# A change to a kernel

A Trainium2 kernel in raw Bass. Each change is traced through the code before it is run; then its result is given, and at the end why.

## The inputs

From the reference program:

~~~python
kernel_name = 'mk_xattn_ffn_d1_seqx_r2_a4c3f5'
~~~

The reference program's inputs, by name, type and shape:

~~~text
x: float32 [16, 256, 512]
ctx_768: float32 [16, 256, 384]
L0_xattn_ln1_g: float32 [512]
L0_xattn_ln1_b: float32 [512]
L0_xattn_ln2_g: float32 [384]
L0_xattn_ln2_b: float32 [384]
L0_xattn_Wq: float32 [512, 512]
L0_xattn_bq: float32 [512]
L0_xattn_Wk: float32 [384, 512]
L0_xattn_bk: float32 [512]
L0_xattn_Wv: float32 [384, 512]
L0_xattn_bv: float32 [512]
L0_xattn_Wo: float32 [512, 512]
L0_xattn_bo: float32 [512]
L0_ffn_fast_b: float32 [16, 16]
L0_ffn_w_fc: float32 [2048, 512]
L0_ffn_w_proj: float32 [512, 2048]
L0_ffn_u: float32 [2048, 16]
L0_ffn_v: float32 [16, 512]
L0_ffn_gate: float32 []
~~~

## The kernel

This version passes the check below. Parts that the changes do not touch are left out, as marked.

~~~python
from contextlib import ExitStack
import concourse.bass as bass
from concourse import mybir
P = 128
ALU = mybir.AluOpType
ACT = mybir.ActivationFunctionType
F32 = mybir.dt.float32
F32R = mybir.dt.float32r
BF16 = mybir.dt.bfloat16
AX_X = mybir.AxisListType.X
HI, LO = 0, 1
EPS = 1e-5
TILES = 4
TOK = TILES * P
NFF = 16
PIECES = 2 * NFF
DVE_STORES = (3,)
ATTENTION = ([("n1T", t) for t in range(4)] + [("n2T", t) for t in range(4)]
             + [("t", 0), ("t", 1), ("t", 2), ("s", 0), ("s", 1), ("s", 2), ("pT", 0), ("s", 3), ("pT", 1),
                ("w", 0), ("w", 1), ("w", 2), ("a", 0), ("a", 1), ("a", 2), ("a", 3)])
BODY = [("x", 0), ("x", 1), ("x", 2), ("x", 3), ("L", 0)] + ATTENTION
def unit_list(b):
    return ATTENTION if isinstance(b, int) and b < 0 else BODY
def units_before(b, kept):
    if isinstance(b, int) and b < 0:
        return 0
    return b * sum(map(kept, BODY)) + sum(map(kept, ATTENTION))
def count(b, unit, kept=lambda u: True):
    seq = unit_list(b)
    return units_before(b, kept) + sum(map(kept, seq[:seq.index(unit) + 1]))
def on_act(unit):
    return unit[0] != "a"
def n_full(b, unit):
    return count(b, unit)
def n_act(b, unit):
    return count(b, unit, on_act)
def n_dve(b, unit):
    return count(b, unit)
def bank_of(b, unit):
    if unit == ("x", 2):
        return "H0"
    if unit == ("x", 3):
        return "H1"
    n = unit_list(b).index(unit)
    if unit_list(b) is ATTENTION and n >= 8:
        return ("G0", "H0", "G1", "H1")[n % 4]
    return f"G{(n if n < 4 else n + 1) % 2}"
def bank_before(b, unit):
    seq, bank = unit_list(b), bank_of(b, unit)
    for u in reversed(seq[:seq.index(unit)]):
        if bank_of(b, u) == bank:
            return b, u
    if isinstance(b, int) and b < 0:
        return None
    for u in reversed(unit_list(b - 1)):
        if bank_of(b - 1, u) == bank:
            return b - 1, u
BODY_TABLE = [
# ... lines 59 to 69 left out
]
def placed(engine, h):
    column = {"pe": 1, "act": 2, "dve": 3, "pool": 3}[engine]
    return [row[0] for row in BODY_TABLE if row[column] == h]
def body_steps(attention, leftover, engine):
    out = ["nX2", ("x", 0), "nX3", ("x", 1)] if engine == "dve" else [("x", 0), ("x", 1)]
    if leftover:
# ... lines 77 to 85 left out
    for j in range(NFF):
        out += [("up", j)]
        out += placed(engine, 2 * j) if attention else []
        out += [("sq", j), ("hi", j)]
        if j >= 2:
            out += [("down", j - 2)]
        out += placed(engine, 2 * j + 1) if attention else []
        out += [("lo", j)]
    return out
def piece_steps():
    out = [("abs", k) for k in range(4)] + [("scale", 0), ("sides", 0)] + [("abs", k) for k in (4, 5)]
    for j in range(PIECES + 3):
        if j % 4 == 3 and j // 4 + 1 < 8:
            out += [("scale", j // 4 + 1)]
        if j + 1 < PIECES:
            out += [("sides", j + 1)]
        if j < PIECES:
            out += [("tern", j)]
        if 1 <= j <= PIECES:
            out += [("turn", j - 1)]
        if j >= 3:
            out += [("store", j - 3)]
        if j < 2 or 3 <= j <= PIECES - 6:
            out += [("abs", j + 6 if j < 2 else j + 5)]
        if j == 18:
            out += ["uprep"]
        if j in (22, 23, 24, 25):
            out += [("ut", j - 22)]
        if j == 30:
            out += ["diag"]
        if j == 32:
            out += ["sprow"]
        if j == 34:
            out += ["sprow_out"]
    return out
def prologue_steps(engine):
    column = {"pe": 1, "act": 2, "dve": 3, "pool": 4}[engine]
    pieces = piece_steps()
    out, done = [], 0
    for row in PROLOGUE_TABLE:
        step = ("job", JOBS.index(row[0])) if row[0] in JOBS else row[0]
        out += pieces[done:row[column]] + [step]
        done = max(done, row[column])
    return out + pieces[done:]
PROLOGUE_TABLE = [
    (("wqT", 0), 0, 0, 1, 1), (("wqT", 1), 0, 0, 2, 2), (("wqT", 2), 0, 0, 2, 2), (("wqT", 3), 0, 0, 3, 4),
    ("b1rep", 2, 0, 3, 5), ("gainK", 2, 0, 3, 5), (("bq", 0), 8, 0, 3, 5), (("wkT", 0), 8, 2, 3, 6),
    (("wkT", 1), 8, 4, 7, 7), (("wkT", 2), 10, 7, 11, 9), ("xs01", 10, 8, 12, 9), ("xs23", 11, 15, 14, 12),
    (("M", 0), 12, 16, 14, 16), ("cs01", 12, 25, 15, 20), ("nx0", 12, 25, 20, 23), ("nx1", 12, 32, 28, 29),
    ("cs23", 18, 32, 31, 32), ("nc0", 21, 32, 31, 32), ("nc1", 26, 32, 39, 34), ("nc2", 31, 37, 42, 38),
    (("M", 1), 33, 39, 43, 40), (("M", 2), 35, 40, 46, 44), ("tb", 35, 40, 46, 45), ("nc3", 35, 40, 46, 53),
    (("n1T", 0), 35, 40, 46, 54), ("nx2", 35, 40, 46, 55), ("nx3", 35, 40, 46, 55), (("M", 3), 35, 40, 46, 55),
    (("n1T", 1), 35, 40, 46, 55), (("wvT", 0), 39, 41, 50, 62), (("n1T", 2), 39, 41, 50, 63),
    (("wvT", 1), 39, 45, 50, 65), (("n1T", 3), 42, 47, 51, 67), (("wvT", 2), 48, 48, 56, 67),
    (("bv", 0), 48, 55, 60, 75), (("wvo", 0), 63, 73, 74, 76), (("n2T", 0), 73, 85, 87, 94),
    (("n2T", 1), 79, 89, 94, 104), (("wvo", 1), 79, 92, 94, 107), (("n2T", 2), 96, 93, 99, 109),
    (("wvo", 2), 96, 93, 103, 124), (("n2T", 3), 102, 97, 111, 141), (("co", 0), 104, 101, 118, 141),
    (("fb", 0), 104, 112, 118, 141), (("t", 0), 117, 117, 122, 141), (("t", 1), 124, 126, 124, 141),
    (("t", 2), 125, 130, 130, 141), ("residual", 131, 133, 132, 143), (("s", 0), 133, 133, 133, 143),
    (("n2", 0), 133, 135, 139, 143), (("s", 1), 133, 140, 144, 143), (("n2", 1), 133, 141, 144, 143),
    (("s", 2), 133, 157, 149, 145), (("n2", 2), 135, 157, 155, 152), (("pT", 0), 143, 158, 160, 156),
    (("n2", 3), 159, 169, 167, 157), (("s", 3), 159, 171, 169, 168), (("pT", 1), 174, 179, 172, 179),
    (("w", 0), 176, 181, 182, 186), (("w", 1), 179, 192, 183, 196), (("w", 2), 197, 203, 199, 213),
    (("a", 0), 204, 209, 203, 216), (("a", 1), 204, 213, 207, 217), ("nX0", 208, 222, 213, 222),
    (("a", 2), 208, 227, 213, 237), ("nX1", 208, 227, 213, 237), (("a", 3), 220, 234, 227, 243),
]
JOBS = ([("wqT", c) for c in range(4)] + [("bq", 0)] + [("wkT", c) for c in range(3)]
        + [("M", c) for c in range(4)] + [("wvT", c) for c in range(3)] + [("bv", 0)]
        + [("wvo", c) for c in range(3)] + [("co", 0), ("fb", 0)])
def mk_xattn_ffn(nc, x, ctx_768, ln1_g, ln1_b, ln2_g, ln2_b, Wq, bq, Wk, bk, Wv, bv, Wo, bo,
                 fast_b, w_fc, w_proj, u, v, gate, out):
    NB, S, D = x.shape
    DC = ctx_768.shape[2]
    E = Wq.shape[1]
    HID = w_fc.shape[0]
    RK = fast_b.shape[0]
    KD, KC, KE = D // P, DC // P, E // P
    NG = NB * S // TOK
    assert S == 256 and D == 512 and E == 512 and HID == NFF * P and RK == 16 and NG == 8
    SM = float(E) ** -0.5
# ... lines 166 to 168 left out
    with ExitStack() as stack:
        def sb(name, shape, dt=F32, where=stack):
            return where.enter_context(nc.sbuf_tensor(name, shape, dt))
        def sem(name):
            return stack.enter_context(nc.semaphore(name))
        fcT = sb("fcT", [P, KD, HID], F32R)
        projT = sb("projT", [P, NFF, D], F32R)
        M = sb("M", [P, 2, KD, DC], F32R)
        Wvo = sb("Wvo", [P, 2, KC, D], F32R)
        uT = sb("uT", [P, HID], F32R)
        FB = sb("FB", [P, KD, P], F32R)
        ident = sb("ident", [P, P])
        identb = sb("identb", [P, P], BF16)
        sprow = sb("sprow", [P, D])
        crow = sb("crow", [P, D])
        bqrow = crow[:, :]
        tbias = sb("tbias", [P, KC])
        scf = sb("scf", [P, NFF])
        half = sb("half", [P, 2, 4])
        spc = sb("spc", [P, KD])
        asum = sb("asum", [P, 8, 4])
        psum4 = sb("proj_row_sums", [P, 4])
        urs = sb("urs", [P, NFF])
        g1c = sb("g1c", [P, KD])
        b1c = sb("b1c", [P, KD])
        g2c = sb("g2c", [P, KC])
# ... lines 195 to 221 left out
        setup = ExitStack()
        wring = sb("wring", [P, 2, 4, D], F32, setup)
        Wq_s = sb("Wq_s", [P, KD, E], F32, setup)
        Wk_s = sb("Wk_s", [P, KC, E], F32, setup)
        WqT = sb("WqT", [P, KE, D], F32, setup)
        WkT = sb("WkT", [P, KE, DC], F32, setup)
        Wv_s = sb("Wv_s", [P, KC, E], F32, setup)
        WvT = sb("WvT", [P, KE, DC], F32, setup)
        Wo_s = sb("Wo_s", [P, KE, D], F32, setup)
        tern = sb("tern", [P, 4, D], BF16, setup)
        unat = sb("unat", [P, NFF, 8, RK], F32, setup)
        ones = sb("ones", [P, P], F32, setup)
        bvrep = sb("bvrep", [P, KE, P], F32, setup)
        above = sb("above", [P, 2, D], BF16, setup)
        below = sb("below", [P, 2, D], BF16, setup)
        absj = sb("absj", [P, 2, D], BF16, setup)
        u_s = sb("u_s", [P, NFF, RK], F32, setup)
        fbT4 = sb("fbT4", [RK, 4, RK], F32, setup)
        uhi = sb("uhi", [P, NFF, RK], F32R, setup)
        setup.close()
        xnT = sb("xnT", [P, 2, KD, TOK], F32R)
        n1T = sb("n1T", [P, 2, KD, TOK], F32R)
        n2T = sb("n2T", [P, 2, KC, TOK], F32R)
        tT = sb("tT", [P, 2, KC, TOK], F32R)
        pT = sb("pT", [P, 2, 2, 2, S], F32R)
# ... lines 247 to 253 left out
        banks = {n: stack.enter_context(nc.psum_tensor(n, [P, 512], F32))
# ... lines 255 to 258 left out
        sides_made = sem("sides_made")
# ... lines 260 to 269 left out
        job_act = sem("job_act")
        job_dve = sem("job_dve")
        own = sem("dve_chain")
        pool_own = sem("pool_chain")
        abs_done = sem("abs_done")
        scales_made = sem("scales_made")
        tern_made = sem("tern_made")
        tern_turned = sem("tern_turned")
        act_stored, dve_stored = sem("pieces_stored_by_ScalarE"), sem("pieces_stored_by_VectorE")
        unat_made = sem("unat_made")
        ut_full = sem("ut_full")
        ut_stored = sem("ut_stored")
        diag_made = sem("diag_made")
# ... lines 283 to 303 left out
        def job_engines(n):
            kind = JOBS[n][0]
            if n < 2:
                return ("dve",)
            if kind == "wvT":
                return ("act",)
            if kind in ("wqT", "wkT"):
                return ("act",) if n % 2 == 0 else ("dve",)
            return ("act", "dve") if kind in ("M", "wvo", "fb") else ("dve",)
        def job_count(n, engine):
            return sum(engine in job_engines(i) for i in range(n + 1))
        def job_read(e, n):
            last = job_engines(n)[-1]
            e.wait_ge(job_act if last == "act" else job_dve, job_count(n, last))
        def run_bodies(e, steps, engine):
            steps(-1, prologue_steps(engine))
            steps(0, body_steps(True, False, engine))
            for b in range(1, NG - 1):
                steps(b, body_steps(True, True, engine))
            steps(NG - 1, body_steps(False, True, engine))
        block = stack.enter_context(nc.Block())
        FBp = FB[:, :, :].rearrange("p k (a h n) -> p k a h n", a=2, h=2)
        def fb_of(bank):
            return bank[:, 0:KD * 64].rearrange("p (k a n) -> p k a n", k=KD, a=2)
        def piece_place(j):
            if j < NFF:
                return fcT[:, :, j * P:(j + 1) * P]
            t, q = (j - NFF) // 4, (j - NFF) % 4
            return projT[:, 4 * q:4 * q + 4, t * P:(t + 1) * P]
        def piece_stored(e, j):
            mine = j % 4 in DVE_STORES
            e.wait_ge(dve_stored if mine else act_stored,
                      sum((i % 4 in DVE_STORES) == mine for i in range(j + 1)))
        def piece_bank(j):
            return banks[f"O{j % 4}"][:, 0:256].bitcast(BF16).rearrange("p (k n) -> p k n", k=4)
        def columns(e, dst, src, to):
            e.dma_start(dst[:, :], src.rearrange("(c p) -> p c", p=P), allow_slow_non_contiguous=True
                        ).then_inc(to, 16)
        @block.sync
        def _(sp):
            for c in range(KD):
                sp.dma_start(Wq_s[:, c, :], Wq[c * P:(c + 1) * P, :]).then_inc(wq_in[c], 16)
            def ring_load(k):
                src = (w_fc.rearrange("(k p) d -> k p d", p=P)[k] if k < NFF
                       else w_proj.rearrange("(t p) (c d) -> t p c d", p=P, d=D)[(k - NFF) // 4][:, k % 4, :])
                sp.dma_start(wring[:, k // 4 % 2, k % 4, :], src).then_inc(ring_in[k % 8], 16)
            def load_next(b):
                sp.wait_ge(n1_made, 4 * (b + 2))
                sp.wait_ge(res_made, 4 * (b + 2))
                sp.dma_start(xb[:, :, :].rearrange("p (c t) d -> p c (t d)", c=2), x_in[b + 2]).then_inc(x_in_s, 16)
                sp.wait_ge(unit_full, n_full(b, ("n2T", 3)))
                sp.wait_ge(n2lo_made, 4 * (b + 2))
                sp.dma_start(ctxb[:, :, :].rearrange("p (c t) d -> p c (t d)", c=2), ctx_in[b + 2]
                             ).then_inc(ctx_in_s, 16)
            def store(g, tiles_of):
                for c in range(2):
                    sp.wait_ge(y_added, 4 * g + 2 * c + 2)
                    sp.dma_start(out_v[g, c], x2[tiles_of][:, 2 * c:2 * c + 2, :].rearrange("p t d -> p (t d)")
                                 ).then_inc(stored, 16)
            sp.dma_start(Wk_s[:, :, :], Wk.rearrange("(c p) e -> p c e", p=P)).then_inc(wk_in, 16)
            for k in range(4):
                ring_load(k)
            sp.dma_start(bqrow, bq.partition_broadcast(P)).then_inc(bq_in, 16)
            sp.dma_start(xb[:, :, :].rearrange("p (c t) d -> p c (t d)", c=2), x_in[0]).then_inc(x_in_s, 16)
            for k in range(4, 8):
# ... lines 369 to 381 left out
            for k in range(8, PIECES):
                sp.wait_ge(sides_made, k - 7)
                ring_load(k)
            load_next(-1)
# ... lines 386 to 394 left out
            sp.dma_start(xb[0:1, 0:2, :].rearrange("p t d -> p (t d)"), x_in[NG - 1][0:1, 0, :]).then_inc(x_in_s, 16)
            sp.wait_ge(unit_full, n_full(NG - 2, ("n2T", 3)))
            sp.wait_ge(n2lo_made, 4 * NG)
            sp.dma_start(ctxb[0:1, 0:2, :].rearrange("p t d -> p (t d)"), ctx_in[NG - 1][0:1, 0, :]
# ... lines 399 to 408 left out
        def _(pool):
            nc.gpsimd.memset(ident[:, :], 0.0).then_inc(pool_own, 1)
            pool.wait_ge(pool_own, 1)
            nc.gpsimd.affine_select(out=ident[:, :], in_=ident[:, :], compare_op=ALU.not_equal, fill=1.0, base=0,
                                    pattern=[[-1, P]], channel_multiplier=1).then_inc(ident_made, 1)
            nc.gpsimd.memset(ones[:, :], 1.0).then_inc(ones_made, 1)
            nc.gpsimd.memset(mhalf[:, :], -0.5).then_inc(pool_own, 1)
            pool.wait_ge(ident_made, 1)
            nc.gpsimd.tensor_copy(identb[:, :], ident[:, :]).then_inc(identb_made, 1)
            pool.wait_ge(pool_own, 2)
            def steps(b, todo, odd=None):
                g = b + 1
                par = 0 if isinstance(b, int) and b < 0 else (odd + 1) % 2 if odd is not None else (b + 1) % 2
                for st in todo:
                    roots = {"xs23": (0, xrs[:, :]), "cs23": (1, crs[:, :]), "xs23+": (2, xrs[:, :]),
                             "cs23+": (3, crs[:, :])}
                    if st[0] == "tern":
                        j = st[1]
                        if j >= 4:
                            pool.wait_ge(tern_turned, j - 3)
                        pool.wait_ge(sides_made, j + 1)
                        nc.gpsimd.tensor_tensor(tern[:, j % 4, :], above[:, j % 2, :], below[:, j % 2, :],
                                                ALU.subtract).then_inc(tern_made, 1)
                    elif st in roots:
                        n, var = roots[st]
                        pool.wait_ge(in_var_made, 2 * g + n + 1)
                        nc.gpsimd.tensor_tensor(var, var, mhalf[:, :], ALU.pow).then_inc(in_rstd_made, 1)
                    elif st[0] == "a":
                        t = st[1]
                        pool.wait_ge(var_made, TILES * g + t + 1)
                        nc.gpsimd.tensor_tensor(nrs[:, t:t + 1], nrs[:, t:t + 1], mhalf[:, 0:1], ALU.pow
                                                ).then_inc(rstd_made, 1)
                    elif st == "tb":
                        pool.wait_ge(job_dve, job_count(JOBS.index(("bq", 0)), "dve"))
                        for m in range(KC):
                            nc.gpsimd.tensor_tensor(x2a[:, m, :], Wk_s[:, m, :], x2a[:, KC, :], ALU.mult
                                                    ).then_inc(tb_products, 1)
                    elif st == "residual":
                        pool.wait_ge(x_in_s, 16 * (g + 1))
                        if isinstance(b, int) and b < 0:
                            pool.wait_ge(job_dve, job_count(JOBS.index(("co", 0)), "dve"))
                            pool.wait_ge(tb_made, KC)
                        elif isinstance(b, int) and b == 0:
                            pool.wait_ge(ut_full, 4)
                        else:
                            pool.wait_ge(stored, 32 * b)
                        for t in range(TILES):
                            nc.gpsimd.tensor_tensor(x2[par][:, t, :], xb[:, t, :], crow[:, :],
                                                    ALU.add).then_inc(res_made, 1)
                    elif st == "out23":
                        for t in range(TILES):
                            pool.wait_ge(y_made, 4 * (b - 1) + t + 1)
                            nc.gpsimd.tensor_tensor(x2[par][:, t, :], x2[par][:, t, :], ybuf[t],
                                                    ALU.add).then_inc(y_added, 1)
            run_bodies(pool, steps, "pool")
            for t in (0, 2):
                pool.wait_ge(y_made, 4 * (NG - 1) + t + 1)
                nc.gpsimd.tensor_tensor(x2[1][:, t, :], x2[1][:, t, :], ybuf[t], ALU.add).then_inc(y_added, 1)
        @block.scalar
        def _(act):
            columns(act, g2c, ln2_g, gains_in)
            columns(act, g1c, ln1_g, gains_in)
            columns(act, b1c, ln1_b, b1_in)
            def job(n):
                kind, c = JOBS[n]
                if "act" not in job_engines(n):
# ... lines 475 to 495 left out
            def unit(b, un):
# ... lines 497 to 506 left out
                    nc.scalar.activation(pbuf[:, t, :], bank[:, 0:S], ACT.Exp, bias=nmax[:, t:t + 1], scale=SM,
                                         accum_out=rowsum[:, t:t + 1]).then_inc(unit_act, 1)
                    return
                act.wait_ge(unit_full, n_full(b, un))
                if kind == "x":
                    if isinstance(b, int) and b == 0 and t == 0:
                        act.wait_ge(tern_made, PIECES)
                    nc.scalar.activation(xnT[:, HI, :, cols], wide, ACT.Copy).then_inc(unit_act, 1)
                elif kind == "L":
                    nc.scalar.activation(tstack[:, :], bank[:, :], ACT.Copy).then_inc(unit_act, 1)
                elif kind == "n1T":
                    if isinstance(b, int) and b < 0 and t == 0:
                        act.wait_ge(tb_products, KC)
                    nc.scalar.activation(n1T[:, HI, :, cols], wide, ACT.Copy).then_inc(unit_act, 1)
                elif kind == "n2T":
                    nc.scalar.activation(n2T[:, HI, :, cols], wide[:, 0:KC, :], ACT.Copy).then_inc(unit_act, 1)
                elif kind == "t":
                    if isinstance(b, int) and b < 0 and t == 0:
# ... lines 525 to 532 left out
            def steps(b, todo, odd=None):
                for st in todo:
# ... lines 535 to 537 left out
                    elif kind == "up":
# ... lines 539 to 541 left out
                        nc.scalar.activation(rbuf[:, j % 2, :], banks[f"H{j % 2}"][:, :], ACT.Relu,
                                             scale=scf[:, j:j + 1]).then_inc(relu_made, 1)
                    elif kind == "hi":
                        act.wait_ge(square_made, NFF * b + j + 1)
# ... lines 546 to 561 left out
                    elif kind == "abs":
                        act.wait_ge(ring_in[j % 8], 16 * (j // 8 + 1))
                        if j >= 2:
                            act.wait_ge(abs_done, j - 1)
                        nc.scalar.activation(absj[:, j % 2, :], wring[:, j // 4 % 2, j % 4, :], ACT.Abs,
                                             accum_out=asum[:, j // 4, j % 4:j % 4 + 1]).then_inc(abs_done, 1)
                    elif kind == "store" and j % 4 not in DVE_STORES:
                        act.wait_ge(tern_turned, j + 1)
                        nc.scalar.activation(piece_place(j), piece_bank(j), ACT.Copy).then_inc(act_stored, 1)
                    elif kind == "ut":
                        act.wait_ge(ut_full, j + 1)
                        nc.scalar.activation(uT[:, j * 512:(j + 1) * 512], banks[f"O{(j + 23) % 4}"][:, :], ACT.Copy
                                             ).then_inc(ut_stored, 1)
            run_bodies(act, steps, "act")
        @block.vector
        def _(dve):
            chain = {"base": 0, "n": 0, "extra": 0}
            def link(ins):
                chain["n"] += 1
                ins.then_inc(own, 1)
                dve.wait_ge(own, chain["base"] + chain["n"])
            def link_to_aggr(ins):
                link(ins)
                nc.vector.memset(spare[:, :], 0.0)
            def job(n):
                kind, c = JOBS[n]
                if "dve" not in job_engines(n):
# ... lines 589 to 622 left out
            def unit(b, un):
# ... lines 624 to 633 left out
                if kind == "a":
# ... lines 635 to 642 left out
                    link(nc.vector.bn_aggr(nmv[:, t, :], nst[:, t, :]))
                    nc.vector.tensor_scalar(nrs[:, t:t + 1], nmv[:, t, 1:2], EPS, None, ALU.add).then_inc(var_made, 1)
                    return
                dve.wait_ge(unit_act, n_act(b, un))
# ... lines 647 to 665 left out
                elif kind == "pT":
                    nc.vector.tensor_tensor(pT[:, LO, t, :, :], bank[:, :].rearrange("p (j q) -> p j q", j=2),
                                            pT[:, HI, t, :, :], ALU.subtract).then_inc(unit_dve, 1)
                    link(nc.vector.reciprocal(rinv[:, 2 * t:2 * t + 2], rowsum[:, 2 * t:2 * t + 2]))
            cur = {"par": 0}
            def evacuate(g, t):
                if isinstance(g, int) and g == NG - 1:
                    dve.wait_ge(down_full, NFF * g + NFF - 2 + t + 1)
                elif t == 0:
                    dve.wait_ge(down_full, NFF * (g + 1))
                if isinstance(g, int) and g == NG - 1:
                    dve.wait_ge(y_added, 4 * g)
                elif t >= 2:
                    dve.wait_ge(unit_full, n_full(g + 1, ("x", t)))
                nc.vector.tensor_tensor(ybuf[t], banks[f"O{t}"][:, :], sprow[:, :], ALU.mult).then_inc(y_made, 1)
            def steps(b, todo, odd=None):
                first = isinstance(b, int) and b < 0
# ... lines 683 to 695 left out
                for st in todo:
# ... lines 697 to 699 left out
                    elif kind == "n2":
                        dve.wait_ge(n2hi_made, 4 * (b + 1) + j + 1)
                        nc.vector.tensor_tensor(n2rows[:, LO, j, 0:DC], ctxb[:, j, :], n2rows[:, HI, j, 0:DC],
                                                ALU.subtract).then_inc(n2lo_made, 1)
                    elif kind == "job":
                        job(j)
# ... lines 706 to 734 left out
                    elif kind[:2] == "nx":
                        t = int(kind[2])
                        if t >= 2:
                            dve.wait_ge(unit_full, n_full(b, ("n1T", t - 2)))
                        elif isinstance(b, int) and b == 0:
                            dve.wait_ge(unit_full, n_full(b, ("x", t + 2)))
# ... lines 741 to 744 left out
                        nc.vector.tensor_scalar(nrm[:, t % 2, :], xb[:, t, :], xmv[:, t, 0:1], xrs[:, t:t + 1],
                                                ALU.subtract, ALU.mult).then_inc(n1_made, 1)
                    elif kind[:2] == "nc":
                        t = int(kind[2])
                        if t == 0:
                            dve.wait_ge(in_rstd_made, 2 * g + 2)
                        nc.vector.tensor_scalar(ctxb[:, t, :], ctxb[:, t, :], cmv[:, t, 0:1], crs[:, t:t + 1],
                                                ALU.subtract, ALU.mult).then_inc(n2_made, 1)
                    elif kind[:2] == "nX":
                        t = int(kind[2])
# ... lines 755 to 758 left out
                        nc.vector.tensor_scalar(nrm[:, t % 2, :], x2[here][:, t, :], nmv[:, t, 0:1], nrs[:, t:t + 1],
                                                ALU.subtract, ALU.mult).then_inc(xn_made, 1)
                    elif kind in ("out01", "out23"):
                        for t in (0, 1) if kind == "out01" else (2, 3):
# ... lines 763 to 767 left out
                    elif kind == "lo":
                        dve.wait_ge(sqhi_made, NFF * b + j + 1)
                        nc.vector.tensor_tensor(qbuf[:, j % 2, LO, :], rbuf[:, j % 2, :], qbuf[:, j % 2, HI, :],
                                                ALU.subtract).then_inc(sqlo_made, 1)
                    elif kind == "scale":
                        dve.wait_ge(abs_done, 4 * j + 4)
                        if j < 4:
                            sc, n = scf[:, 4 * j:4 * j + 4], 4
                            link(nc.vector.tensor_scalar(sc, asum[:, j, :], 1.0 / D, EPS, ALU.mult, ALU.max))
                        else:
                            sc, n = spc[:, j - 4:j - 3], 1
                            link(nc.vector.tensor_reduce(psum4[:, j - 4:j - 3], asum[:, j, :], AX_X, ALU.add))
                            link(nc.vector.tensor_scalar(sc, psum4[:, j - 4:j - 3], 1.0 / HID, EPS, ALU.mult, ALU.max))
                        nc.vector.tensor_scalar(half[:, j % 2, 0:n], sc, 0.5, None, ALU.mult
                                                ).then_inc(scales_made, 1)
                        dve.wait_ge(scales_made, j + 1)
                    elif kind == "sides":
                        gr, i = j // 4, j % 4
                        bound = half[:, gr % 2, i if gr < 4 else 0:(i if gr < 4 else 0) + 1]
                        w = wring[:, gr % 2, i, :]
                        if j >= 2:
                            dve.wait_ge(tern_made, j - 1)
                        nc.vector.tensor_scalar(above[:, j % 2, :], w, bound, None, ALU.is_gt)
                        nc.vector.tensor_scalar(below[:, j % 2, :], w, -1.0, bound, ALU.mult, ALU.is_gt
                                                ).then_inc(sides_made, 1)
                    elif kind == "store" and j % 4 in DVE_STORES:
                        dve.wait_ge(tern_turned, j + 1)
                        nc.vector.tensor_copy(piece_place(j), piece_bank(j)).then_inc(dve_stored, 1)
                    elif kind == "uprep":
                        dve.wait_ge(lowrank_in, 16 * 7)
                        link(nc.vector.reciprocal(urs[:, :], scf[:, :]))
                        link(nc.vector.tensor_scalar(urs[:, :], urs[:, :], gatec[:, 0:1], None, ALU.mult))
# ... lines 800 to 812 left out
                    elif kind == "sprow_out":
                        dve.wait_ge(sprow_full, 1)
                        nc.vector.tensor_copy(sprow[:, :], banks["O0"][:, :]).then_inc(sprow_made, 1)
                        dve.wait_ge(sprow_made, 1)
                if not first and not (isinstance(b, int) and b == NG - 1):
                    assert chain["n"] == PER_BODY + (STATISTICS if isinstance(b, int) and b == 0 else 0)
            STATISTICS = 2 + 2
            PER_BODY = STATISTICS + 4 + 8 + 2
# ... lines 821 to 828 left out
        def _(pe):
            pe.wait_ge(ident_made, 1)
            def job(n):
                kind, c = JOBS[n]
                bank = banks[f"H{n % 2}"]
# ... lines 834 to 874 left out
                elif kind == "fb":
                    pe.wait_ge(lowrank_in, 16 * 7)
                    for k in range(KD):
                        mm = pe.matmul(bank[:, k * 64:(k + 1) * 64], v_s[:, k * P:(k + 1) * P],
                                       fbT4[:, :, :].rearrange("s i r -> s (i r)"), start=True, stop=True)
                mm.then_inc(job_full, 1)
            def products(bank, pairs):
                for i, (w, m) in enumerate(pairs):
                    mm = pe.matmul(bank, w, m, start=(i == 0), stop=(i == len(pairs) - 1))
                return mm
            THREE = [(HI, HI), (HI, LO), (LO, HI)]
            def unit(b, un):
# ... lines 887 to 911 left out
                elif kind == "t":
                    if isinstance(b, int) and b < 0 and t == 0:
                        job_read(pe, JOBS.index(("M", KD - 1)))
                    pe.wait_ge(unit_dve, n_dve(b, ("n1T", 3)))
                    mm = products(bank[:, :], [(M[:, w, k, cols], n1T[:, m, k, :]) for k in range(KD) for w, m in THREE])
                elif kind == "s":
# ... lines 918 to 922 left out
                elif kind == "w":
                    if t == 0:
                        pe.wait_ge(n2lo_made, 4 * (b + 2))
                        pe.wait_ge(unit_dve, n_dve(b, ("pT", 1)))
                    for c in range(2):
                        mm = products(bank[:, c * S:(c + 1) * S], [(n2rows[:, w, 2 * c + j, cols], pT[:, m, c, j, :])
# ... lines 929 to 935 left out
                elif kind == "a":
# ... lines 937 to 940 left out
                    mm = products(bank[:, :], [(tT[:, w, k, cols], Wvo[:, m, k, :]) for k in range(KC)
                                               for w, m in THREE])
                mm.then_inc(unit_full, 1)
            def turn_free(j):
                if j >= 4:
                    piece_stored(pe, j - 4)
            def down(b, j):
                pe.wait_ge(sqlo_made, NFF * b + j + 1)
                if j == 0:
                    if isinstance(b, int) and b == 0:
                        for k in range(4):
                            piece_stored(pe, PIECES - 4 + k)
                        pe.wait_ge(sprow_made, 1)
                    else:
                        pe.wait_ge(y_made, 4 * b)
                for t in range(TILES):
                    for h in (HI, LO):
                        mm = pe.matmul(banks[f"O{t}"][:, :], qbuf[:, j % 2, h, t * P:(t + 1) * P], projT[:, j, :],
                                       start=(j == 0 and h == HI), stop=(j == NFF - 1 and h == LO))
                mm.then_inc(down_full, 1)
            def steps(b, todo, odd=None):
                for st in todo:
# ... lines 963 to 967 left out
                    elif kind == "up":
# ... lines 969 to 980 left out
                        pe.matmul(banks[f"H{j % 2}"][:, :], uT[:, j * P:(j + 1) * P], tstack[:, :],
                                  start=False, stop=True).then_inc(up_full, 1)
                    elif kind == "down":
                        down(b, j)
                    elif kind == "down-":
                        down(b - 1, j)
                    elif kind == "turn":
                        pe.wait_ge(tern_made, j + 1)
                        if j == 0:
                            pe.wait_ge(identb_made, 1)
                        turn_free(j)
                        if j >= 23:
                            pe.wait_ge(ut_stored, min(j - 22, 4))
                        ps = banks[f"O{j % 4}"][:, 0:256].bitcast(BF16)
                        for k in range(4):
                            mm = pe.transpose(ps[:, k * P:(k + 1) * P], tern[:, j % 4, k * P:(k + 1) * P], identb[:, :])
                        mm.then_inc(tern_turned, 1)
                    elif kind == "ut":
                        if j == 0:
                            pe.wait_ge(unat_made, 1)
                        turn_free(j + 23)
                        for i in range(4):
                            mm = pe.transpose(banks[f"O{(j + 23) % 4}"][:, i * P:(i + 1) * P],
                                              unat[:, 4 * j + i, :, :].rearrange("p i r -> p (i r)"), ident[:, :])
                        mm.then_inc(ut_full, 1)
                    elif kind == "sprow":
                        pe.wait_ge(diag_made, 1)
                        piece_stored(pe, PIECES - 4)
                        for t in range(KD):
                            mm = pe.matmul(banks["O0"][:, t * P:(t + 1) * P], ones[:, :], bvrep[:, t, :],
                                           start=True, stop=True)
                        mm.then_inc(sprow_full, 1)
            run_bodies(pe, steps, "pe")
            for t in range(TILES):
                for j in (NFF - 2, NFF - 1):
                    if t == 0:
                        pe.wait_ge(sqlo_made, NFF * (NG - 1) + j + 1)
                    for h in (HI, LO):
                        mm = pe.matmul(banks[f"O{t}"][:, :], qbuf[:, j % 2, h, t * P:(t + 1) * P], projT[:, j, :],
                                       start=False, stop=(j == NFF - 1 and h == LO))
                mm.then_inc(down_full, 1)
_INS = ['x', 'ctx_768', 'L0_xattn_ln1_g', 'L0_xattn_ln1_b', 'L0_xattn_ln2_g', 'L0_xattn_ln2_b', 'L0_xattn_Wq',
        'L0_xattn_bq', 'L0_xattn_Wk', 'L0_xattn_bk', 'L0_xattn_Wv', 'L0_xattn_bv', 'L0_xattn_Wo', 'L0_xattn_bo',
        'L0_ffn_fast_b', 'L0_ffn_w_fc', 'L0_ffn_w_proj', 'L0_ffn_u', 'L0_ffn_v', 'L0_ffn_gate']
_OUTS = [((16, 256, 512), 'float32')]
def kernel(**inputs):
# ... lines 1027 to 1032 left out
    for name in _INS:
        a = _np.ascontiguousarray(inputs[name])
        arrays[f"in_{name}_dram"] = a
        args.append(nc.dram_tensor(f"in_{name}_dram", a.shape, _mybir.dt.from_np(a.dtype), kind="ExternalInput").ap())
    for i, (shape, dtype) in enumerate(_OUTS):
        dt = _mybir.dt.from_np(_np.dtype(dtype))
        args.append(nc.dram_tensor(f"out_{i}_dram", shape, dt, kind="ExternalOutput").ap())
# ... lines 1040 to 1044 left out
~~~

## The check

Each version is built for the chip and then run in the instruction-level simulator with its race detector on. The run must end, and the outputs must be finite and agree with the reference within bounds. A version can fail by a data race, a semaphore race, a deadlock, NaN or inf, wrong values, a read of memory that it has not written, or a refusal by the build. The simulator fills memory that was never written with NaN and refuses most reads of bytes that still belong to an earlier tile.

## Change 1, to the kernel above

~~~diff
--- before.py
+++ after.py
@@ -14,7 +14,7 @@
 TOK = TILES * P
 NFF = 16
 PIECES = 2 * NFF
-DVE_STORES = (3,)
+DVE_STORES = ()
 ATTENTION = ([("n1T", t) for t in range(4)] + [("n2T", t) for t in range(4)]
              + [("t", 0), ("t", 1), ("t", 2), ("s", 0), ("s", 1), ("s", 2), ("pT", 0), ("s", 3), ("pT", 1),
                 ("w", 0), ("w", 1), ("w", 2), ("a", 0), ("a", 1), ("a", 2), ("a", 3)])
@@ -99,8 +99,6 @@
             out += [("scale", j // 4 + 1)]
         if j + 1 < PIECES:
             out += [("sides", j + 1)]
-        if j < PIECES:
-            out += [("tern", j)]
         if 1 <= j <= PIECES:
             out += [("turn", j - 1)]
         if j >= 3:
@@ -185,6 +183,7 @@
         tbias = sb("tbias", [P, KC])
         scf = sb("scf", [P, NFF])
         half = sb("half", [P, 2, 4])
+        nhalf = sb("minus_half", [P, 2, 4])
         spc = sb("spc", [P, KD])
         asum = sb("asum", [P, 8, 4])
         psum4 = sb("proj_row_sums", [P, 4])
@@ -228,12 +227,11 @@
         Wv_s = sb("Wv_s", [P, KC, E], F32, setup)
         WvT = sb("WvT", [P, KE, DC], F32, setup)
         Wo_s = sb("Wo_s", [P, KE, D], F32, setup)
-        tern = sb("tern", [P, 4, D], BF16, setup)
+        above = sb("above", [P, 4, D], BF16, setup)
         unat = sb("unat", [P, NFF, 8, RK], F32, setup)
         ones = sb("ones", [P, P], F32, setup)
         bvrep = sb("bvrep", [P, KE, P], F32, setup)
-        above = sb("above", [P, 2, D], BF16, setup)
-        below = sb("below", [P, 2, D], BF16, setup)
+        below = sb("below", [P, 4, D], BF16, setup)
         absj = sb("absj", [P, 2, D], BF16, setup)
         u_s = sb("u_s", [P, NFF, RK], F32, setup)
         fbT4 = sb("fbT4", [RK, 4, RK], F32, setup)
@@ -273,7 +271,6 @@
         pool_own = sem("pool_chain")
         abs_done = sem("abs_done")
         scales_made = sem("scales_made")
-        tern_made = sem("tern_made")
         tern_turned = sem("tern_turned")
         act_stored, dve_stored = sem("pieces_stored_by_ScalarE"), sem("pieces_stored_by_VectorE")
         unat_made = sem("unat_made")
@@ -335,7 +332,7 @@
             e.wait_ge(dve_stored if mine else act_stored,
                       sum((i % 4 in DVE_STORES) == mine for i in range(j + 1)))
         def piece_bank(j):
-            return banks[f"O{j % 4}"][:, 0:256].bitcast(BF16).rearrange("p (k n) -> p k n", k=4)
+            return banks[f"O{j % 4}"][:, :].rearrange("p (k n) -> p k n", k=4)
         def columns(e, dst, src, to):
             e.dma_start(dst[:, :], src.rearrange("(c p) -> p c", p=P), allow_slow_non_contiguous=True
                         ).then_inc(to, 16)
@@ -422,14 +419,7 @@
                 for st in todo:
                     roots = {"xs23": (0, xrs[:, :]), "cs23": (1, crs[:, :]), "xs23+": (2, xrs[:, :]),
                              "cs23+": (3, crs[:, :])}
-                    if st[0] == "tern":
-                        j = st[1]
-                        if j >= 4:
-                            pool.wait_ge(tern_turned, j - 3)
-                        pool.wait_ge(sides_made, j + 1)
-                        nc.gpsimd.tensor_tensor(tern[:, j % 4, :], above[:, j % 2, :], below[:, j % 2, :],
-                                                ALU.subtract).then_inc(tern_made, 1)
-                    elif st in roots:
+                    if st in roots:
                         n, var = roots[st]
                         pool.wait_ge(in_var_made, 2 * g + n + 1)
                         nc.gpsimd.tensor_tensor(var, var, mhalf[:, :], ALU.pow).then_inc(in_rstd_made, 1)
@@ -510,7 +500,7 @@
                 act.wait_ge(unit_full, n_full(b, un))
                 if kind == "x":
                     if isinstance(b, int) and b == 0 and t == 0:
-                        act.wait_ge(tern_made, PIECES)
+                        act.wait_ge(sides_made, PIECES)
                     nc.scalar.activation(xnT[:, HI, :, cols], wide, ACT.Copy).then_inc(unit_act, 1)
                 elif kind == "L":
                     nc.scalar.activation(tstack[:, :], bank[:, :], ACT.Copy).then_inc(unit_act, 1)
@@ -778,17 +768,18 @@
                             sc, n = spc[:, j - 4:j - 3], 1
                             link(nc.vector.tensor_reduce(psum4[:, j - 4:j - 3], asum[:, j, :], AX_X, ALU.add))
                             link(nc.vector.tensor_scalar(sc, psum4[:, j - 4:j - 3], 1.0 / HID, EPS, ALU.mult, ALU.max))
-                        nc.vector.tensor_scalar(half[:, j % 2, 0:n], sc, 0.5, None, ALU.mult
+                        nc.vector.tensor_scalar(half[:, j % 2, 0:n], sc, 0.5, None, ALU.mult)
+                        nc.vector.tensor_scalar(nhalf[:, j % 2, 0:n], sc, -0.5, None, ALU.mult
                                                 ).then_inc(scales_made, 1)
                         dve.wait_ge(scales_made, j + 1)
                     elif kind == "sides":
                         gr, i = j // 4, j % 4
-                        bound = half[:, gr % 2, i if gr < 4 else 0:(i if gr < 4 else 0) + 1]
+                        row = slice(i, i + 1) if gr < 4 else slice(0, 1)
                         w = wring[:, gr % 2, i, :]
-                        if j >= 2:
-                            dve.wait_ge(tern_made, j - 1)
-                        nc.vector.tensor_scalar(above[:, j % 2, :], w, bound, None, ALU.is_gt)
-                        nc.vector.tensor_scalar(below[:, j % 2, :], w, -1.0, bound, ALU.mult, ALU.is_gt
+                        if j >= 4:
+                            dve.wait_ge(tern_turned, j - 3)
+                        nc.vector.tensor_scalar(above[:, j % 4, :], w, half[:, gr % 2, row], None, ALU.is_gt)
+                        nc.vector.tensor_scalar(below[:, j % 4, :], w, nhalf[:, gr % 2, row], -1.0, ALU.is_lt, ALU.mult
                                                 ).then_inc(sides_made, 1)
                     elif kind == "store" and j % 4 in DVE_STORES:
                         dve.wait_ge(tern_turned, j + 1)
@@ -985,15 +976,18 @@
                     elif kind == "down-":
                         down(b - 1, j)
                     elif kind == "turn":
-                        pe.wait_ge(tern_made, j + 1)
+                        pe.wait_ge(sides_made, j + 1)
                         if j == 0:
                             pe.wait_ge(identb_made, 1)
                         turn_free(j)
                         if j >= 23:
                             pe.wait_ge(ut_stored, min(j - 22, 4))
-                        ps = banks[f"O{j % 4}"][:, 0:256].bitcast(BF16)
                         for k in range(4):
-                            mm = pe.transpose(ps[:, k * P:(k + 1) * P], tern[:, j % 4, k * P:(k + 1) * P], identb[:, :])
+                            cols = slice(k * P, (k + 1) * P)
+                            pe.matmul(banks[f"O{j % 4}"][:, cols], above[:, j % 4, cols], identb[:, :],
+                                      start=True, stop=False)
+                            mm = pe.matmul(banks[f"O{j % 4}"][:, cols], below[:, j % 4, cols], identb[:, :],
+                                           start=False, stop=True)
                         mm.then_inc(tern_turned, 1)
                     elif kind == "ut":
                         if j == 0:
~~~

### Trace

1. The hunks, in order.
 - `DVE_STORES = ()`: every piece store moves to ScalarE.
 - `piece_steps`: 32 `("tern", j)` entries go, so the list that `PROLOGUE_TABLE` indexes becomes shorter.
 - `nhalf`, [P, 2, 4] F32, is added.
 - `above` takes the place of `tern` (4 slots). `below` takes 4 slots where `above` and `below` had 2 each.
 - Semaphore `tern_made` goes.
 - `piece_bank` is now the whole fp32 bank O{j%4}.
 - GpSimd loses the subtract.
 - ScalarE at body 0 `("x", 0)` waits on `sides_made` instead of `tern_made`.
 - `scale` writes `half` and `nhalf`.
 - `sides` waits on `tern_turned` and writes a 0/-1 `below`.
 - `turn` becomes two accumulating matmuls per 128-column block.

2. Values. Is the result the same ternary? `above` is w > s/2, giving 0 or 1. `below` is (w < -s/2) * -1, giving 0 or -1. A matmul against `identb` gives the transpose of each. `start=True, stop=False` followed by `start=False, stop=True` on the same columns adds them. The Trainium skill's PSUM page says that a first matmul clears written-bits over the whole bank, without changing data. Block k's pair is finished before block k+1 starts, so the clear harms nothing. The bf16 operands and fp32 output are legal, and [P, 4, 128] fp32 fills exactly 2 KiB, one bank. The values hold.

3. Placement. Old: `tern` 4096 bytes, later `above` 2048 plus `below` 2048. New: `above` 4096, later `below` 4096. The setup layout is therefore unchanged apart from 32 bytes of `nhalf`. `xnT` (2·4·512·4 = 16 KiB) lies over `wring` (16 KiB). The last DVE readers of `wring` are the `sides` steps, and `sides_made >= 32` covers them and, through the wait on `abs_done` in `scale`, the `abs` readers on ScalarE. The allocations in lines 247 to 253 are not printed.

4. Reuse of `above` and `below`. `sides j` for j >= 4 waits `tern_turned >= j-3`, meaning turn j-4 is complete, and turn j-4 is the last reader of slot j%4. For j=4 this is turn 0; for j=31 it is turn 27. The new `half` write carries no increment, but `nhalf` follows on the same queue and `scales_made` is awaited after it, so one instruction and a completed wait separate the write of `half` from its read as a scalar. The operand form, a pointer scalar followed by an immediate, uses the same two kinds as before.

5. Stores. `piece_stored(e, j)` now has `mine` False for every j, so it waits `act_stored >= j+1`. ScalarE's `store` branch accepts all j, so 32 increments arrive, in order. The count is consistent.

6. Does the shorter list keep the engines' interleavings compatible? `prologue_steps` emits `pieces[done:row[column]]` before each row, with unchanged numbers. The new indices follow.
 - The prefix occupies 0-7.
 - Block 0 starts at 8, block 1 at 10, block 2 at 13, block 3 at 15, block 4 at 20.
 - Blocks 7, 11, 15 and 19 have an added scale, and block 18 has `uprep`.
 - Block 7 starts at 32, block 11 at 49, block 15 at 66, block 18 at 79, block 19 at 84, block 20 at 89, block 21 at 93, block 22 at 97.

 The list totals 144 entries, where it had 176.

7. First trips. DVE before `("M", 0)` (column 14) holds `sides` 0 to 3, which need no turn. DVE before `("M", 1)` (column 43) holds `sides 10` at 41, needing turn 6 at 34. TensorE can stop at `("M", 3)` (column 35) for bank H1, with turn 6 already issued. That closes with nothing to spare.

8. A middle trip. DVE runs up to 50 before `n1T 2`, including `scale 3` at 49, which needs `abs 15` at 48. ScalarE reaches that after `n1T 3` (47) and `wvT 2` (48). TensorE can deliver both: `n1T 3` needs DVE work from column 46, and `wvT 2` follows turn 9 (index 46), whose `sides 9` (37) and `store 5` (39) are done. This one proceeds.

9. The later rows. For `n2T 0` (73, 85, 87), `scale 5` at 84 needs `abs 23` at 82, and `sides 20` at 85 needs turn 16 at 76. For `n2T 2` (96, 93, 99), TensorE before 96 runs through turn 20 at 94, needing `store 16` at 87, which ScalarE issues before `n2T 1` (89). Both proceed.

10. Row `(("n2T", 3), 102, 97, 111, 141)`. Block 22 is `sides 23` at 97, `turn 21` at 98, `store 19` at 99, `abs 27` at 100, `ut 0` at 101.
 - TensorE emits entries below 102 first, so `ut 0` precedes its `n2T 3`.
 - ScalarE emits entries below 97 first. Earlier rows took its `done` only to 93, so `store 19` comes after its `n2T 3`.

 Is there a wait in both directions?
 - `ut 0` runs `turn_free(0 + 23)`, hence `piece_stored(pe, 19)`. With empty `DVE_STORES` this is `act_stored >= 20`, and the twentieth increment is `store 19`.
 - ScalarE's `unit` runs `act.wait_ge(unit_full, n_full(b, un))`. For `("n2T", 3)` in the attention list that is position 7, so `unit_full >= 8`. Only TensorE's `mm.then_inc(unit_full, 1)` raises it, and the eighth raise is TensorE's `n2T 3`, queued behind `ut 0`.

 TensorE stands at 19 of 20 stores and ScalarE at 7 of 8 units. Each holds the increment that the other needs behind its own wait. No other engine raises either semaphore in the printed lines.

11. Was this cycle there before? Step 10's indices came from removing the terns. With the 22 terns 0 to 21 ahead of it, block 22 started at 119, so `ut 0` lay past TensorE's column 102 and followed `n2T 3`. `store 19` was then on VectorE as well (19 % 4 = 3). The removal without new columns created the inversion.

12. Remaining places. `cols` and `row` are locals assigned before use in the printed branches. Link counts are untouched, since the new `nhalf` instruction is not a link. Parts of `body_steps`, `job`, `kernel`, `steps` and `unit` are not printed, but both waits of the cycle and both orders are printed.

13. Weighing. Data, banks and slot reuse held up. The cycle between TensorE at `ut 0` and ScalarE at `n2T 3` is fixed by program order, so it is met on every schedule, during the prologue and before any output. The forecast is a deadlock.

Verdict before the run: it deadlocks (chance of passing: 4 in 100).

### Result

The version deadlocked.

~~~text
DeadlockException: Deadlock detected!
simulate(): machine quiescent with 19 timeline(s) still parked — deadlock:
  Core 0: PE waits for ACT, ACT waits for PE.
  Core 0: PE is stuck at I-4382 (Matmult, kernel.py:997): pieces_stored_by_ScalarE (S
~~~

## Trying a fix

Step 10 found this cycle: TensorE and ScalarE wait on each other, and `pieces_stored_by_ScalarE` is `act_stored`, the semaphore behind `ut 0`. The message is cut after that name. Deleting the `("tern", j)` entries shifted every `PROLOGUE_TABLE` column. A repair must restore the indices; inert entries realign all rows together.

~~~diff
--- before.py
+++ after.py
@@ -100,4 +100,6 @@
         if j + 1 < PIECES:
             out += [("sides", j + 1)]
+        if j < PIECES:
+            out += [("tern", j)]
         if 1 <= j <= PIECES:
             out += [("turn", j - 1)]
~~~

The list has 176 entries again: `store 19` is at 122, before ScalarE's `t 1` (126), and `ut 0` at 124 follows `n2T 3`. The entries issue nothing, and GpSimd's printed branches ignore them. The stricter `sides` wait seems to close: `sides 9` needs turn 5, which TensorE reaches after `n1T 1` without DVE's `M 2`. The main risk is an unprinted buffer laid over `above` or `below`, now read by TensorE. Chance of passing: 82 in 100.

The patched version passed the check.

The run confirms that the restored indices remove the deadlock and that the two-matmul transpose agrees with the reference, in simulation; the patched version was not run on a chip. "shifted every `PROLOGUE_TABLE` column" is false: the columns stayed, and the entries behind the first tern moved. "A repair must restore the indices" is too strict: columns recomputed for the shorter list could also keep `ut 0` behind `n2T 3`. The `sides 9` argument also assumes the left-out waits of `job`. The patch cures the fault and adds no wait. It keeps 32 entries that do nothing.

## Why change 1 failed

The rule is that each engine issues in program order, so a wait must not stand ahead of an increment that the other engine needs in order to answer it. `PROLOGUE_TABLE` fixes that order by counting entries of `piece_steps`. Before the change the tern entries kept `ut 0` behind TensorE's `n2T 3`, and VectorE made that store.

A chip would hang too (not run): the code's waits cannot be met, and the Trainium skill's page on debugging hangs lists unsatisfiable semaphore waits as a cause.

The trace in hindsight. The forecast was right, and step 10 decided it. The counts in steps 6 and 11 hold.

One omission: `scale 6` is entry 102, below VectorE's column 103 at `wvo 2`, and needs `abs 27` at entry 100, which ScalarE also queues behind `n2T 3`. VectorE likely parks there too, as a consequence.

The deadlocked run left the values untested. The patched version keeps the two-matmul transpose and the new slots of `above` and `below`, and its pass bears out the outcome of steps 2 and 4.

To carry over. When a change adds or removes entries in a step list that a table cuts by fixed positions, keep the positions or recheck the cuts for every engine. An awaited increment may lie behind a wait on another engine, but only if that wait can be met without what the first wait holds back. Check that the waits and the program orders of all engines together form no cycle.
